# A change to a kernel

A Trainium2 kernel in raw Bass. Each change is traced through the code before it is run; then its result is given, and at the end why.

## The inputs

The reference program's inputs, by name, type and shape:

~~~text
x: float32 [4, 256, 256]
itok_BxS_13_99985: int32 [4, 256]
ctx_2048: float32 [4, 256, 256]
L0_ffn_gate_cp: float32 [2033]
L0_ffn_up_cp: float32 [2033]
L0_ffn_down_cp: float32 [2033]
L1_xattn_Wq: float32 [256, 256]
L1_xattn_bq: float32 [256]
L1_xattn_Wkv: float32 [256, 512]
L1_xattn_bkv: float32 [512]
L1_xattn_Wp: float32 [256, 256]
L1_xattn_bp: float32 [256]
L1_ffn_sw1: float32 [128, 256]
L1_ffn_swg: float32 [128, 256]
L1_ffn_sw2: float32 [256, 128]
L1_ffn_rw1: float32 [16, 128, 64]
L1_ffn_rwg: float32 [16, 128, 64]
L1_ffn_rw2: float32 [16, 64, 128]
L1_ffn_Wg: float32 [16, 256]
L1_ffn_Wdown: float32 [64, 256]
L1_ffn_Wup: float32 [256, 64]
L1_ffn_biases: float32 [16]
~~~

## The kernel

This version passes the check below. Parts that the changes do not touch are left out, as marked.

~~~python
import math
from contextlib import ExitStack
import numpy as np
import concourse.bass as bass
from concourse import mybir
FP32, FP32R, BF16 = mybir.dt.float32, mybir.dt.float32r, mybir.dt.bfloat16
I32, U16, U8 = mybir.dt.int32, mybir.dt.uint16, mybir.dt.uint8
ACT, ALU, AX = mybir.ActivationFunctionType, mybir.AluOpType, mybir.AxisListType
P = 128
T, D = 1024, 256
NT, NK = T // P, D // P
HALF = 512
NE0 = 4
VOCAB = 12500
INTER = 1024
NC = INTER // P
NCP = int(INTER * D / 128.9)
# ... lines 18 to 22 left out
RING = 4
def spline_tables():
    n = T * D
    t = np.linspace(0.0, NCP - 1.0, n, dtype=np.float64)
    seg = np.clip(np.floor(t).astype(np.int64), 0, NCP - 2).reshape(INTER, 2, P)
    step = (NCP - 1.0) / (n - 1)
    i = np.arange(INTER)
    first = 127 * (i // 64) + 2 * (i % 64)
    cr = 0.5 * np.array([[0, -1, 2, -1], [2, 0, -5, 3], [0, 1, 4, -3], [0, 0, -1, 1]], np.float64)
    a = np.zeros((4, 4, 2, 2, INTER))
    for c in range(2):
        middle = (256.0 * i + 128.0 * c + 63.5) * step
        for side in range(2):
            g = middle - (first - 1 + c + side)
            for q in range(4):
# ... lines 38 to 52 stand in the diff
    return b.astype(np.uint32).view(np.float32)
class Chain:
    def __init__(self, eng, sem):
        self.eng, self.sem, self.n, self.loop = eng, sem, 0, 0
# ... lines 57 to 66 left out
def schedule():
    order = [("norm", 0, n) for n in range(4)]
    order += [("z", j) for j in range(3)] + [("spline", 0)]
    for j in range(16):
# ... lines 71 to 73 left out
        if 1 + j < 12:
            order.append(("spline", 1 + j))
# ... lines 76 to 88 left out
BANKS = {"spline": 2, "gu": 2, "y": 0}
ORDER = schedule()
FIRST, _n = {}, 0
for _entry in ORDER:
    FIRST[_entry] = _n
# ... lines 94 to 96 left out
KV = range(FIRST[("key", 0)], FIRST[("key", 0)] + 8)
ATTENTION = ORDER.index(("query", 3)) + 1
def drained(n):
    return n + 1 if n < KV[0] else n + 1 - len(KV)
def build(nc, x, ident, ctx_t, tok, cpw, table, stacked, upper, wq, bq, wkv, bkv, bv_t, wp, bp,
# ... lines 102 to 104 left out
    wrow = nc.dram_tensor("router_rows", (NE, T), FP32, kind="Internal").ap()
    es = ExitStack()
    with es:
        limit = nc.sbuf_usable_end
        at = {"": (nc.sbuf_base + 63) // 64 * 64}
        def place(region, name, shape, dt):
            size = int(np.prod(shape[1:])) * {FP32: 4, FP32R: 4, I32: 4, BF16: 2, U16: 2, U8: 1}[dt]
            offset = at[region]
            at[region] = offset + (size + 63) // 64 * 64
            assert at[region] <= limit, (name, at[region], limit)
            return nc.alloc_sbuf_tensor_at(name, shape, dt, offset=offset)
# ... lines 116 to 119 left out
        hh = place("", "hh", [P, NK, T], FP32R)
        hl = place("", "hl", [P, NK, T], FP32R)
        idf = place("", "idf", [P, P], FP32)
        idb = place("", "idb", [P, P], BF16)
        NH = 3
        gate_s = [place("", f"gate_s{n}", [P, HALF], FP32) for n in range(NH)]
        prod = [place("", f"prod{n}", [P, HALF], FP32) for n in range(NH)]
        ph = [place("", f"ph{n}", [P, HALF], FP32R) for n in range(NH)]
        pl = [place("", f"pl{n}", [P, HALF], FP32R) for n in range(NH)]
# ... lines 129 to 139 left out
        base = at[""]
        at["A"] = base
        ch = place("A", "ch", [P, NK, T], FP32R)
        cl = place("A", "cl", [P, NK, T], FP32R)
        wkvh = place("A", "wkvh", [P, NK, 2 * D], FP32R)
        wkvl = place("A", "wkvl", [P, NK, 2 * D], FP32R)
        w3h = [place("A", f"w3h{m}", [P, NK, T], FP32R) for m in range(2)]
        w3l = [place("A", f"w3l{m}", [P, NK, T], FP32R) for m in range(2)]
        at["S"] = at["A"]
        dnh = place("A", "dnh", [P, NC, D], FP32R)
        dnl = place("A", "dnl", [P, NC, D], FP32R)
# ... lines 151 to 166 stand in the diff
        ks = place("K", "ks", [P, NT * HEADS], FP32)
        krs = place("K", "krs", [P, NT * HEADS], FP32)
        vround = place("K", "vround", [P, NK, T], BF16)
        at["B"] = base
# ... lines 171 to 178 left out
        qT = [place("B", f"qT{n}", [P, T], BF16) for n in range(2)]
        kT = [place("B", f"kT{n}", [P, T], BF16) for n in range(2)]
        pu = [place("B", f"pu{n}", [P, T], U16) for n in range(4)]
        pT = [place("B", f"pT{n}", [P, T], BF16) for n in range(4)]
# ... lines 183 to 188 left out
        at["C"] = at["B"]
# ... lines 190 to 219 left out
        at["D"] = base
        xlh = place("D", "xlh", [P, T], FP32R)
        xll = place("D", "xll", [P, T], FP32R)
# ... lines 223 to 227 left out
        wT = place("D", "wT", [NE, T], FP32)
        wb = [place("D", f"wb{n}", [P, T], FP32) for n in range(2)]
        sq = [place("D", f"sq{n}", [P, HALF], FP32)[:, :] for n in range(4)]
        hp = [place("D", f"hp{n}", [P, HALF], FP32)[:, :] for n in range(4)]
        eh = [place("D", f"eh{n}", [P, HALF], FP32R)[:, :] for n in range(4)]
        el = [place("D", f"el{n}", [P, HALF], FP32R)[:, :] for n in range(4)]
        (ah, sh_h), (al, sh_l), res = (hh[:, 0, :], hh[:, 1, :]), (hl[:, 0, :], hl[:, 1, :]), xn
        assert at["D"] <= at["B"], (at["D"], at["B"])
        psum = es.enter_context(nc.psum_tensor("psum", [P, 8, HALF], FP32))
        bank = [psum[:, n, :] for n in range(8)]
        scores = [psum[:, 2 * n:2 * n + 2, :].rearrange("p b k -> p (b k)") for n in range(3)]
# ... lines 239 to 250 stand in the diff
            "o_high", "moe_high", "moe_low", "e1_low", "latent_high", "latent_low",
            "probs", "weights", "squared", "scaled", "expert_high", "expert_low", "expert_sum",
            "acc_high", "acc_low", "res_ready")}
        block = es.enter_context(nc.Block())
        def half(ap, n):
            return ap[:, n * HALF:(n + 1) * HALF]
        def plain(ap):
# ... lines 258 to 264 stand in the diff
        tile_slot = [(1 + t + (t > 5)) % 3 for t in range(NT)]
        prep_slot = (1 + 6) % 3
        assert (NT + 1) % 3 == 0
        PAIR_STEPS = 2 * (NT + 2)
# ... lines 269 to 282 left out
        def _(sp):
            def load(dst, src, name):
                sp.dma_start(dst, src).then_inc(S[name], 16)
            def row(v, n):
                return v.rearrange("(a d) -> a d", a=1).broadcast_to((P, n))
            for n in range(2):
# ... lines 289 to 305 stand in the diff
            load(wpraw[:, :, :], wp.rearrange("(k p) n -> p k n", p=P), "moe_in")
            load(bpb[:, :], row(bp, D), "moe_in")
            load(swraw[:, :, 0, :], swg_t.rearrange("(k p) n -> p k n", p=P), "moe_in")
            load(swraw[:, :, 1, :], sw1_t.rearrange("(k p) n -> p k n", p=P), "moe_in")
            load(s2raw[:, :], sw2_t, "moe_in")
            load(wgraw[:, :, :], wg_t.rearrange("(k p) n -> p k n", p=P), "moe_in")
            for n in range(2):
                load(wdraw[:, :, n * LAT:(n + 1) * LAT], wdown_t.rearrange("(k p) n -> p k n", p=P), "moe_in")
                load(wuraw[n * LAT:(n + 1) * LAT, :], wup_t, "moe_in")
            load(biasb[:, :], row(biases, NE), "moe_in")
            load(e2raw[:, :, :], rw2_t, "moe_in")
            for n in range(2):
                for m, w in ((0, rwg_t), (1, rw1_t)):
                    load(e1raw[n * LAT:(n + 1) * LAT, :, m, :], w, "e1_in")
            sp.wait_ge(S["drained"], drained(FIRST[("wturn", 1)]))
            sp.dma_start(wrow, wT[:, :]).then_inc(S["wrow_out"], 16)
            sp.wait_ge(S["wrow_out"], 16)
            def spread(e, n, first):
                if not first:
                    sp.wait_ge(S["scaled"], 2 * (e - 1))
                sp.dma_start(wb[n][:, :], wrow[bass.ds(e, 1), :].broadcast_to((P, T))).then_inc(S[f"wb_in{n}"], 16)
            spread(0, 0, True)
            spread(1, 1, True)
            with sp.Fori(1, NE // 2) as i:
                spread(2 * i, 0, False)
                spread(2 * i + 1, 1, False)
            for n in range(4):
                sp.wait_ge(S["res_ready"], n + 1)
                sp.dma_start(out_v[:, 2 * n:2 * n + 2, :], res[:, 2 * n:2 * n + 2, :]).then_inc(S["out_done"], 16)
            sp.wait_ge(S["out_done"], 64)
# ... lines 336 to 375 stand in the diff
                                       bk[:, :].unsqueeze(1).broadcast_to((P, NT, D)),
                                       ALU.add).then_inc(S["k_biased"], 1)
            kg = kraw[:, :, :].rearrange("p t (h d) -> p (t h) d", d=HD)
            for step, factor in ((1, krs), (2, ks)):
                pool.wait_ge(S["k_scales"], step)
                pool.tensor_tensor(kg, kg, factor[:, :].unsqueeze(2).broadcast_to((P, NT * HEADS, HD)),
                                   ALU.mult).then_inc(S["k_steps"], 1)
# ... lines 383 to 387 left out
            for n in range(2):
                pool.memset(xq[n][:, :, :], 0.0).then_inc(S["zeroed"], 1)
                pool.memset(xk[n][:, :, :], 0.0).then_inc(S["zeroed"], 1)
            pool.memset(qint[:, :, D:], 0.0).then_inc(S["zeroed"], 1)
# ... lines 392 to 398 stand in the diff
                if not first:
                    pool.wait_ge(S["prepped"], h - 1)
                    pool.wait_ge(S["exped"], 8 * (h - 1))
                pool.tensor_copy(xq[n][:, :, 0:3 * HD].rearrange("p t (r d) -> p t r d", r=3),
                                 qint[:, :, bass.ds(h * HD, HD)].unsqueeze(2)
                                 .broadcast_to((P, NT, 3, HD))).then_inc(S["built"], 1)
# ... lines 405 to 411 left out
            pool.wait_ge(S["moe_in"], MOE_LOADS)
            pool.tensor_tensor(X[:, :, :], X[:, :, :], bpb[:, :].unsqueeze(1).broadcast_to((P, NT, D)),
                               ALU.add).then_inc(S["bp_added"], 1)
            def low(dst_ap, raw, high, n, name):
                pool.wait_ge(S["moe_high"], n)
                pool.tensor_tensor(dst_ap, raw, plain(high), ALU.subtract).then_inc(S[name], 1)
            low(wpl[:, :, :], wpraw[:, :, :], wph[:, :, :], 1, "moe_low")
            low(swl[:, :, :, :].rearrange("p k m n -> p (k m n)"), swraw[:, :, :, :].rearrange("p k m n -> p (k m n)"),
                swh[:, :, :, :].rearrange("p k m n -> p (k m n)"), 2, "moe_low")
            low(s2l[:, :], s2raw[:, :], s2h[:, :], 3, "moe_low")
            low(wgl[:, :, :], wgraw[:, :, :], wgh[:, :, :], 4, "moe_low")
            low(wdl[:, :, :], wdraw[:, :, :], wdh[:, :, :], 5, "moe_low")
            low(wul[:, :], wuraw[:, :], wuh[:, :], 6, "moe_low")
            low(e2[:, :, 1, :], e2raw[:, :, :], e2[:, :, 0, :], 7, "moe_low")
# ... lines 426 to 428 left out
            for g in range(4):
                rows = e1[LAT:P, 4 * g:4 * g + 4, :, :].rearrange("p e m n -> p (e m n)")
                low(rows, e1raw[LAT:P, 4 * g:4 * g + 4, :, :].rearrange("p e m n -> p (e m n)"), rows, 8 + g, "e1_low")
# ... lines 432 to 436 left out
            def scale(k, e, u, first):
                if u % 2 == 0:
                    pool.wait_ge(S[f"wb_in{u // 2}"], 8 * (e - u // 2) + 16)
                pool.wait_ge(S["drained"], drained(MOE0) + 2 * k + 1)
                pool.tensor_tensor(hp[u], hp[u], half(wb[u // 2][:, :], u % 2), ALU.mult).then_inc(S["scaled"], 1)
            expert_halves(pool, scale)
        @block.scalar
        def _(act):
            def copy(o, i, name, **k):
                act.activation(o, i, ACT.Copy, **k).then_inc(S[name], 1)
# ... lines 447 to 459 stand in the diff
                act.wait_ge(S["drained"], product_done(j))
                if j >= NH:
                    act.wait_ge(S["low_ready"], j - NH + 1)
                    act.wait_ge(S["summed"], j - NH + 1)
                copy(ph[j % NH][:, :], prod[j % NH][:, :], "high_ready")
            def root(layer):
                act.wait_ge(S["variance"], layer + 1)
                if layer == 0:
                    act.wait_ge(S["zeroed"], 1)
                act.activation(std[:, :], mv[:, :, 1], ACT.Sqrt, bias=eps[:, :]).then_inc(S["std_ready"], 1)
            def gates(j, n, func):
                act.wait_ge(S["filled"], n + 1)
                if j >= NH:
                    act.wait_ge(S["drained"], product_done(j - NH))
                act.activation(gate_s[j % NH][:, :], bank[n % RING], func).then_inc(S["activated"], 1)
            def norm_highs(entry):
                n, q = FIRST[entry], entry[2]
                act.wait_ge(S["filled"], n + 1)
                copy(half(hh[:, q % 2, :], q // 2), bank[n % RING], "norm_high")
            root(0)
            controls(0)
            for entry in ORDER[:ATTENTION]:
                kind, n = entry[0], FIRST[entry]
                if kind == "norm":
                    layer, q = entry[1:]
                    if q == 0 and layer:
                        root(layer)
                        if layer == 2:
                            act.wait_ge(S["wq_in"], 32)
                            copy(wqh[:, :, :], wqraw[:, :, :], "wq_high")
                    norm_highs(entry)
                elif kind in ("z", "gu"):
                    j = entry[1]
                    gates(j, n, ACT.Silu)
                    if 0 < j < 16:
                        highs(j - 1)
                    if j >= 15:
# ... lines 497 to 509 stand in the diff
                        act.wait_ge(S["mask_ready"], 3)
                    copy(*piece(k, True), "piece_high")
                    if k == 2:
                        act.wait_ge(S["wkv_in"], 48)
                        copy(wkvh[:, :, :], wkvraw[:, :, :], "wkv_high")
                elif kind in ("key", "value"):
                    q = entry[1]
# ... lines 517 to 523 stand in the diff
                        act.activation(half(vt[:, q // 2, :], q % 2), bank[n % RING], ACT.Identity,
                                       bias=bv[:, q // 2:q // 2 + 1]).then_inc(S["kv_plain"], 1)
            act.wait_ge(S["moe_in"], MOE_LOADS)
            copy(wph[:, :, :], wpraw[:, :, :], "moe_high")
            copy(swh[:, :, :, :].rearrange("p k m n -> p (k m n)"), swraw[:, :, :, :].rearrange("p k m n -> p (k m n)"),
                 "moe_high")
            copy(s2h[:, :], s2raw[:, :], "moe_high")
            copy(wgh[:, :, :], wgraw[:, :, :], "moe_high")
            copy(wdh[:, :, :], wdraw[:, :, :], "moe_high")
            copy(wuh[:, :], wuraw[:, :], "moe_high")
            copy(e2[:, :, 0, :], e2raw[:, :, :], "moe_high")
            def key_turn(h, n):
                act.wait_ge(S["prepped"], h + 1)
                copy(kT[n][:, :], bank[2 * prep_slot + 1].bitcast(BF16), "kT_ready")
# ... lines 538 to 551 left out
            def evac_scalar(g, t, fresh):
# ... lines 553 to 555 left out
                copy(pT[t % 4][:, :], turned.bitcast(U16), "evac_a")
            act.wait_ge(S["prepped"], 1)
            copy(kT[0][:, :], bank[2 * prep_slot + 1].bitcast(BF16), "kT_ready")
            head_scalar(0, 0, True, 0)
            act.wait_ge(S["e1_in"], 64)
            for g in range(4):
                copy(e1[:, 4 * g:4 * g + 4, :, :].rearrange("p e m n -> p (e m n)"),
# ... lines 563 to 568 left out
            for q in range(4):
                n = FIRST[("oturn", q)]
                act.wait_ge(S["filled"], n + 1)
                copy(half(hh[:, q % 2, :], q // 2), bank[n % RING], "o_high", scale=sv[:, q % 2:q % 2 + 1])
# ... lines 573 to 576 left out
            for q in range(2):
                n = FIRST[("latent", q)]
                act.wait_ge(S["filled"], n + 1)
                copy(half(xlh[:, :], q), bank[n % RING], "latent_high")
            n = FIRST[("router", 0)]
            act.wait_ge(S["filled"], n + 1)
            act.activation(prob[:, :, :].rearrange("p t e -> p (t e)"), bank[n % RING][:, 0:P], ACT.Sigmoid)\
               .then_inc(S["probs"], 1)
            for q in range(2):
# ... lines 586 to 588 left out
                act.activation(gate_s[j % NH][:, :], gate_s[j % NH][:, :], ACT.Square).then_inc(S["squared"], 1)
            act.wait_ge(S["filled"], FIRST[("gu", 33)] + 2)
            for q in range(2):
                act.wait_ge(S["drained"], drained(FIRST[("gu", 32 + q)] + 1))
                copy(half(sh_h, q), prod[(32 + q) % NH][:, :], "high_ready")
            def rectify(k, u, first):
                act.wait_ge(S["filled"], MOE0 + 2 * k + 1)
                if not first:
                    act.wait_ge(S["drained"], drained(MOE0) + 2 * (k - 4) + 1)
                act.activation(sq[u], bank[(MOE0 + 2 * u) % RING], ACT.Relu).then_inc(S["act_own"], 1)
# ... lines 599 to 615 left out
        def _(dve):
            own = Chain(dve, S["vec_own"])
            def sub(o, a, b, name, k=1):
                dve.tensor_tensor(o, plain(a), plain(b), ALU.subtract).then_inc(S[name], k)
            def norm(layer):
                if layer == 0:
                    dve.wait_ge(S["x_in"], 32)
# ... lines 623 to 630 left out
                for t in range(NT):
                    dve.tensor_scalar(xn[:, t, :], X[:, t, :], mv[:, t, 0:1], rstd[:, t:t + 1],
                                      ALU.subtract, ALU.mult).then_inc(S["norm_ready"], 1)
            def norm_lows(entry):
                n, (layer, q) = FIRST[entry], entry[1:]
                dve.wait_ge(S["norm_high"], 4 * layer + q + 1)
                sub(half(hl[:, q % 2, :], q // 2), bank[n % RING], half(hh[:, q % 2, :], q // 2), "drained")
            def product(j, n, b):
                if j < 16:
                    dve.wait_ge(S["masked"], j + 1)
                elif j < 32:
                    dve.wait_ge(S["activated"], j + 1)
                    dve.wait_ge(S["filled"], n + 2)
                else:
                    dve.wait_ge(S["squared"], j - 31)
                    dve.wait_ge(S["filled"], n + 2)
                if j >= NH:
                    dve.wait_ge(S["high_ready"], j - NH + 1)
                    dve.wait_ge(S["low_ready"], j - NH + 1)
                dve.tensor_tensor(prod[j % NH][:, :], gate_s[j % NH][:, :], bank[b % RING],
                                  ALU.mult).then_inc(S["drained"], 1 + b - n)
            def lows(j):
                dve.wait_ge(S["high_ready"], j + 1)
                if j >= NH:
                    dve.wait_ge(S["summed"], j - NH + 1)
                sub(pl[j % NH][:, :], prod[j % NH][:, :], ph[j % NH][:, :], "low_ready")
# ... lines 657 to 664 left out
            def masks():
                dve.wait_ge(S["tok_in"], 16)
# ... lines 667 to 669 left out
                own.wait()
                dve.tensor_scalar(mask[0][:, :], mask[1][:, :], -1.0, 1.0, ALU.mult, ALU.add).then_inc(S["mask_ready"], 1)
                dve.wait_ge(S["mask_ready"], 1)
                for e in range(1, NE0 - 1):
# ... lines 674 to 683 stand in the diff
                dve.wait_ge(S["k_biased"], 1)
                own.link(dve.tensor_reduce(kmax[:, :], kg, AX.X, ALU.max, apply_absolute_value=True))
                own.link(dve.tensor_scalar(ks[:, :], kmax[:, :], 1.0 / 127.0, 1e-8, ALU.mult, ALU.max))
                dve.reciprocal(krs[:, :], ks[:, :]).then_inc(S["k_scales"], 1)
# ... lines 688 to 690 left out
                own.link(dve.tensor_scalar(sv[:, :], sv[:, :], 1.0 / 127.0, 1e-8, ALU.mult, ALU.max))
# ... lines 692 to 696 left out
                for part in range(3):
                    if part < NK:
                        k = part
                        own.link(dve.tensor_scalar(vt[:, k, :], vt[:, k, :], rsv[:, k:k + 1], MAGIC, ALU.mult, ALU.add))
# ... lines 701 to 706 left out
            dve.wait_ge(S["ctx_high"], 1)
            sub(cl[:, :, :], craw[:, :, :], ch[:, :, :], "ctx_low")
            kv = key_value_steps()
            for entry in ORDER[:ATTENTION]:
                kind, n = entry[0], FIRST[entry]
                if kind == "norm":
                    layer, q = entry[1:]
                    if q == 0 and layer:
                        add_sums(layer - 1)
                        norm(layer)
                        if layer == 2:
                            dve.wait_ge(S["wq_high"], 1)
                            sub(wql[:, :, :], wqraw[:, :, :], wqh[:, :, :], "wq_low")
                    norm_lows(entry)
                    if q == 3 and layer == 0:
                        masks()
# ... lines 723 to 731 stand in the diff
                    j = entry[1]
                    product(j, n, n + 1)
                    lows(j)
                    next(kv, None)
                elif kind == "spline":
# ... lines 737 to 752 stand in the diff
                elif kind == "vturn":
                    k = entry[1]
                    if k == 0:
                        for _ in kv:
                            pass
                    dve.wait_ge(S["filled"], n + 1)
                    dve.tensor_copy(vint[:, :, k * P:(k + 1) * P],
                                    bank[n % RING].bitcast(BF16).rearrange("p (t d) -> p t d", t=NT))\
                       .then_inc(S["drained"], 1)
                elif kind == "query":
                    q = entry[1]
                    t2 = slice(2 * q, 2 * q + 2)
                    qf = qraw[:, t2, :].rearrange("p t d -> p (t d)")
# ... lines 766 to 772 stand in the diff
                    dve.wait_ge(S["drained"], drained(n))
                    own.link(dve.tensor_reduce(qmax[:, t2, :], qg.rearrange("p (t h) d -> p t h d", t=2),
                                               AX.X, ALU.max, apply_absolute_value=True))
                    own.link(dve.tensor_scalar(qs[:, t2, 0:HEADS], qmax[:, t2, :], 0.25 / 127.0, 1e-8, ALU.mult, ALU.max))
                    own.mark(dve.tensor_scalar(nqs[:, t2, 0:HEADS], qs[:, t2, 0:HEADS], -1.0, None, ALU.mult))
                    own.link(dve.reciprocal(qrs[:, t2, :], qs[:, t2, 0:HEADS]))
                    own.link(dve.tensor_scalar(qrs[:, t2, :], qrs[:, t2, :], 0.25, None, ALU.mult))
                    own.link(dve.tensor_tensor(qg, qg, qrs[:, t2, :].rearrange("p t h -> p (t h)").unsqueeze(2)
                                               .broadcast_to((P, 2 * HEADS, HD)), ALU.mult))
# ... lines 782 to 792 left out
            def head_output(h, n):
                dve.wait_ge(S["mix_done"], 8 * h + 8)
                dve.tensor_tensor(O[:, :, bass.ds(h * HD, HD)], mixed.rearrange("p (t d) -> p t d", t=NT),
                                  rz[n][:, :].unsqueeze(2).broadcast_to((P, NT, HD)), ALU.mult).then_inc(S["head_out"], 1)
            def head_vector(h, n, first, g0):
                begin = first and n == 0
                dve.wait_ge(S["built"], 4 * h + 4)
                for t in range(NT):
# ... lines 801 to 812 left out
                    dve.tensor_scalar(smax[t % 4][:, 1:2], smax[t % 4][:, 0:1], nqsh[n][:, t:t + 1], LOG255,
                                      ALU.mult, ALU.add).then_inc(S["maxed"], 1)
# ... lines 815 to 834 left out
            for q in range(4):
                n = FIRST[("oturn", q)]
                dve.wait_ge(S["o_high"], q + 1)
                dve.scalar_tensor_tensor(half(hl[:, q % 2, :], q // 2), bank[n % RING], sv[:, q % 2:q % 2 + 1],
                                         plain(half(hh[:, q % 2, :], q // 2)), ALU.mult, ALU.subtract).then_inc(S["drained"], 1)
            dve.wait_ge(S["bp_added"], 1)
            for q in range(4):
                n = FIRST[("proj", q)]
                dve.wait_ge(S["filled"], n + 1)
                o = X[:, 2 * q:2 * q + 2, :].rearrange("p t d -> p (t d)")
                dve.tensor_tensor(o, o, bank[n % RING], ALU.add).then_inc(S["drained"], 1)
            dve.wait_ge(S["drained"], drained(FIRST[("proj", 3)]))
# ... lines 847 to 849 left out
            for q in range(2):
                n = FIRST[("latent", q)]
                dve.wait_ge(S["latent_high"], q + 1)
                sub(half(xll[:, :], q), bank[n % RING], half(xlh[:, :], q), "drained")
            def stage_in(e, n, first):
                if not first:
                    dve.wait_ge(S["filled"], MOE0 + 4 * (e - 1))
# ... lines 857 to 881 left out
            dve.tensor_tensor(prob[:, :, :], prob[:, :, :], psum8[:, :].unsqueeze(2).broadcast_to((P, NT, NE)),
                              ALU.mult).then_inc(S["drained"], 1)
# ... lines 884 to 890 left out
            for q in range(2):
                n = FIRST[("wturn", q)]
                dve.wait_ge(S["filled"], n + 1)
                dve.tensor_copy(half(wT[:, :], q), bank[n % RING][0:NE, :]).then_inc(S["drained"], 1)
            def hidden(k, u, first):
                dve.wait_ge(S["squared"], 2 + k + 1)
                dve.wait_ge(S["filled"], MOE0 + 2 * k + 2)
# ... lines 898 to 900 left out
                dve.tensor_tensor(hp[u], sq[u], bank[(MOE0 + 2 * u + 1) % RING], ALU.mult).then_inc(S["drained"], 2)
# ... lines 902 to 920 left out
            for q in range(4):
                dve.wait_ge(S["filled"], FINAL0 + q + 1)
                o = (slice(None), slice(2 * q, 2 * q + 2), slice(None))
                dve.tensor_tensor(res[o].rearrange("p t d -> p (t d)"), X[o].rearrange("p t d -> p (t d)"),
                                  bank[(FINAL0 + q) % RING], ALU.add).then_inc(S["res_ready"], 1)
        @block.tensor
        def _(pe):
            def free(n, count=1):
                for b in range(n, n + count):
                    if b >= RING:
# ... lines 931 to 933 left out
                        else:
                            pe.wait_ge(S["drained"], drained(last))
# ... lines 936 to 944 left out
            def normal(k, h):
                return both(hh, hl, ALL, k, cols(h * HALF, HALF))
            def norm_turns(entry, src):
                n, q = FIRST[entry], entry[-1]
                free(n)
                k, h = q % 2, q // 2
                for t in range(4):
                    mm = pe.transpose(bank[n % RING][:, t * P:(t + 1) * P], src[:, 4 * h + t, k * P:(k + 1) * P], idf[:, :])
                mm.then_inc(S["filled"], 1)
            def projected(n, o_lhs, o_rhs, extra=None):
                free(n)
                for t in range(2):
                    o = bank[n % RING][:, t * D:(t + 1) * D]
                    for k in range(NK):
                        mm = mm3(o, o_lhs(k, t), o_rhs(k), k == 0, k == NK - 1)
                mm.then_inc(S["filled"], 1)
# ... lines 961 to 968 left out
            def hidden_parts(j):
                return lambda t: both(ph[j % NH], pl[j % NH], ALL, cols(t * P))
            pe.wait_ge(S["ident_in"], 16)
            for entry in ORDER[:ATTENTION]:
                kind, n = entry[0], FIRST[entry]
# ... lines 974 to 977 left out
                elif kind == "z":
# ... lines 979 to 982 left out
                    if j < 2:
                        pe.wait_ge(S["drained"], drained(FIRST[("norm", 0, 2 * h + 1)]))
                    free(n)
                    for k in range(NK):
                        mm = mm3(bank[n % RING], both(ch, cl, ALL, k, cols(e * D + f * P)), normal(k, h), k == 0, k == 1)
                    mm.then_inc(S["filled"], 1)
                elif kind == "y":
                    j = entry[1]
                    if j < 16:
                        e, f = j // 4, j // 2 % 2
                        sums(j, hidden_parts(j), both(ch, cl, ALL, f, cols(e * D, D)), j < 2, j >= 14)
# ... lines 994 to 1006 stand in the diff
                    for m in range(2):
                        for k in range(NK):
                            mm = mm3(bank[(n + m) % RING], both(w3h[m], w3l[m], ALL, k, cols(c * P)), normal(k, h), k == 0, k == 1)
                        mm.then_inc(S["filled"], 1)
                elif kind == "spline":
# ... lines 1012 to 1022 stand in the diff
                    if q == 0:
                        pe.wait_ge(S["wkv_low"], 1)
                    projected(n, lambda k, t: both(ch, cl, ALL, k, cols((2 * q + t) * P)),
                              lambda k: both(wkvh, wkvl, ALL, k, cols(0, D)))
                elif kind == "value":
                    q = entry[1]
                    free(n)
                    for k in range(NK):
                        mm = mm3(bank[n % RING], both(wkvh, wkvl, ALL, k, cols(D + q // 2 * P)),
                                 both(ch, cl, ALL, k, cols(q % 2 * HALF, HALF)), k == 0, k == 1)
                    mm.then_inc(S["filled"], 1)
                elif kind == "vturn":
# ... lines 1035 to 1037 left out
                    pe.wait_ge(S["identb"], 1)
                    for t in range(NT):
                        mm = pe.transpose(bank[n % RING].bitcast(BF16)[:, t * P:(t + 1) * P],
                                          vround[:, k, t * P:(t + 1) * P], idb[:, :])
                    mm.then_inc(S["filled"], 1)
                elif kind == "query":
# ... lines 1044 to 1046 left out
                    if q % 2 == 0:
                        pe.wait_ge(S["drained"], drained(FIRST[("norm", 2, q + 1)]))
# ... lines 1049 to 1098 left out
            pe.wait_ge(S["drained"], drained(FIRST[("query", 3)]))
# ... lines 1100 to 1117 left out
            for q in range(4):
                n = FIRST[("proj", q)]
                if q % 2 == 0:
                    pe.wait_ge(S["drained"], drained(FIRST[("oturn", q + 1)]))
# ... lines 1122 to 1125 left out
            for h in range(2):
                n = FIRST[("latent", h)]
                pe.wait_ge(S["drained"], drained(FIRST[("norm", 3, 2 * h + 1)]))
# ... lines 1129 to 1131 left out
                mm.then_inc(S["filled"], 1)
            n = FIRST[("router", 0)]
            free(n)
            for t in range(NT):
                for k in range(NK):
                    mm = mm3(bank[n % RING][:, t * NE:(t + 1) * NE], both(hh, hl, ALL, k, cols(t * P)), both(wgh, wgl, ALL, k),
                             k == 0, k == 1)
            mm.then_inc(S["filled"], 1)
            for h in range(2):
                n = FIRST[("gu", 32 + h)]
                free(n, 2)
                for m in range(2):
                    for k in range(NK):
                        mm = mm3(bank[(n + m) % RING], both(swh, swl, ALL, k, m), normal(k, h), k == 0, k == 1)
                    mm.then_inc(S["filled"], 1)
            for q in range(2):
                n = FIRST[("wturn", q)]
                free(n)
                pe.wait_ge(S["drained"], drained(FIRST[("router", 0)]))
                for t in range(4):
                    mm = pe.transpose(bank[n % RING][0:NE, t * P:(t + 1) * P], prob[:, 4 * q + t, :], idf[:, :])
                mm.then_inc(S["filled"], 1)
            def gates_ups(k, e, u, first):
                if u % 2 == 0:
                    pe.wait_ge(S["stage_in"], e + 1)
                for m in range(2):
                    pe.wait_ge(S["drained"], drained(MOE0) + 2 * k + m - RING)
                    o = bank[(MOE0 + 2 * u + m) % RING]
                    pe.matmul(o, e1s[u // 2][:, m, :], half(xlh[:, :], u % 2), start=True, stop=False)
                    pe.matmul(o, e1s[u // 2][:, m, :], half(xll[:, :], u % 2), start=False, stop=True).then_inc(S["filled"], 1)
# ... lines 1162 to 1177 left out
            for q in range(4):
                n = FINAL0 + q
                pe.wait_ge(S["drained"], drained(n - RING))
                for t in range(2):
                    tile = cols((2 * q + t) * P)
                    o = bank[n % RING][:, t * D:(t + 1) * D]
                    mm3(o, both(sh_h, sh_l, ALL, tile), both(s2h, s2l, ALL), True, False)
                    mm = mm3(o, both(ah, al, ALL, tile), both(wuh, wul, ALL), False, True)
                mm.then_inc(S["filled"], 1)
def kernel(**inputs):
    import concourse.bacc as bacc
    from concourse.bass_utils import run_bass_kernel_spmd as run
    a = {k: np.asarray(v) for k, v in inputs.items()}
    turned = lambda v: np.ascontiguousarray(np.swapaxes(v, -1, -2))
# ... lines 1192 to 1199 stand in the diff
        "x": np.ascontiguousarray(a["x"].reshape(T, D)),
        "ident": np.eye(P, dtype=np.float32),
        "ctx_t": turned(a["ctx_2048"].reshape(T, D)),
        "tok": np.ascontiguousarray(a["itok_BxS_13_99985"].reshape(T)),
        "cpw": cpw, "table": table, "stacked": stacked, "upper": np.ascontiguousarray(upper),
        "wq": a["L1_xattn_Wq"], "bq": a["L1_xattn_bq"], "wkv": a["L1_xattn_Wkv"], "bkv": a["L1_xattn_bkv"],
        "bv_t": turned(a["L1_xattn_bkv"][D:].reshape(NK, P)),
# ... lines 1207 to 1215 left out
    out = nc.dram_tensor("out", (T, D), FP32, kind="ExternalOutput").ap()
    build(nc, out=out, **args)
    r = run(nc, [{f"in_{n}": v for n, v in arrays.items()}], core_ids=[0])
    return r.results[0]["out"].reshape(a["x"].shape)
~~~

## The check

Each version is built for the chip and then run in the instruction-level simulator with its race detector on. The run must end, and the outputs must be finite and agree with the reference within bounds. A version can fail by a data race, a semaphore race, a deadlock, NaN or inf, wrong values, a read of memory that it has not written, or a refusal by the build. The simulator fills memory that was never written with NaN and refuses most reads of bytes that still belong to an earlier tile.

## Change 1, to the kernel above

~~~diff
--- before.py
+++ after.py
@@ -38,15 +38,19 @@
                 for p in range(q, 4):
                     a[:, q, side, c] += cr[:, p, None] * math.comb(p, q) * g ** (p - q)
     u = ((np.arange(P) - 63.5) * step)[None, :] ** np.arange(4)[:, None]
-    u16 = np.tile(u, (4, 1)).astype(np.float32)
-    high = round_12(u16)
+    high = round_12(np.tile(u, (4, 1)).astype(np.float32))
     low = round_12((np.tile(u, (4, 1)) - high).astype(np.float32))
-    stacked = np.zeros((P, P), np.float32)
-    stacked[0:16], stacked[16:32], stacked[32:48], stacked[48:64] = high, low, high, low
+    stacked = np.zeros((2, 2, 2, 16, P), np.float32)
+    by_side = np.zeros((P, 2, P), np.float32)
+    for side in range(2):
+        stacked[:] = 0.0
+        stacked[:, side, 0], stacked[:, side, 1] = high, low
+        by_side[:, side] = stacked.reshape(P, P)
     upper = (seg - (first[:, None, None] - 1 + np.arange(2)[None, :, None])).transpose(2, 1, 0)
     assert upper.min() == 0 and upper.max() == 1
-    table = np.tile(a.reshape(16, 4, INTER), (4, 1, 1)).astype(np.float32)
-    return table, stacked, upper.astype(np.int32)
+    by_row = a.reshape(16, 2, 2, INTER).transpose(1, 0, 2, 3)
+    table = np.broadcast_to(by_row[None, :, None], (2, 2, 2, 16, 2, INTER)).reshape(P, 2, INTER).astype(np.float32)
+    return table, by_side, upper.astype(np.int32)
 def round_12(x):
     b = x.view(np.uint32).astype(np.uint64)
     b = (b + 0x7FF + ((b >> 12) & 1)) & 0xFFFFF000
@@ -151,16 +155,15 @@
         craw = place("S", "craw", [P, NK, T], FP32)
         wkvraw = place("S", "wkvraw", [P, NK, 2 * D], FP32)
         toki = place("S", "toki", [P, T], I32)
-        wraw = [place("A", f"wraw{n}", [P, HALF], FP32) for n in range(2)]
         side = place("A", "side", [P, 2, T], I32)
-        u_raw = prod[NH - 1][:, 0:P]
-        u_r = place("A", "u_r", [P, P], FP32R)
+        u_raw = prod[NH - 1][:, 0:2 * P]
+        u_r = place("A", "u_r", [P, 2, P], FP32R)
         mask = [place("A", f"mask{e}", [P, T], BF16) for e in range(NE0)]
         at["K"] = at["A"]
-        cps = place("A", "cps", [64, 3, T], FP32)
-        tab = place("A", "tab", [64, 4, T], FP32)
-        df = [place("A", f"df{n}", [64, HALF], FP32) for n in range(2)]
-        dst = [place("A", f"dst{n}", [P, HALF], FP32R) for n in range(4)]
+        cps = [place("A", f"cps{n}", [P, 2, T], FP32) for n in range(2)]
+        tab = place("A", "tab", [P, 2, T], FP32)
+        df = [place("A", f"df{n}", [P, HALF], FP32) for n in range(2)]
+        dst = [place("A", f"dst{n}", [P, HALF], FP32R) for n in range(2)]
         kraw = place("K", "kraw", [P, NT, D], FP32)
         vt = place("K", "vt", [P, NK, T], FP32)
         kmax = place("K", "kmax", [P, NT * HEADS], FP32)
@@ -239,12 +242,12 @@
         turned = bank[6].bitcast(BF16)
         mixed = bank[7][:, 0:P]
         S = {n: sem(n) for n in (
-            "x_in", "ident_in", "identb", "ctx_in", "tok_in", "cp_in", "tab_in", "side_in", "wkv_in", "wq_in", "moe_in",
+            "x_in", "ident_in", "identb", "ctx_in", "tok_in", "cp_in0", "cp_in1", "cp_in2", "tab_in", "side_in", "wkv_in", "wq_in", "moe_in",
             "e1_in", "wrow_out", "wb_in0", "wb_in1", "stage_in", "stage_out", "out_done",
             "zeroed", "filled", "drained", "vec_own", "act_own", "summed", "residual",
             "variance", "std_ready", "norm_ready", "norm_high", "ctx_high", "ctx_low", "mask_ready",
             "activated", "masked", "high_ready", "low_ready",
-            "control", "control_high", "control_low", "piece_raw", "piece_high", "piece_low",
+            "control", "control_high", "control_low", "selected", "piece_high",
             "kv_plain", "k_biased", "k_scales", "k_steps", "k_ready", "v_round", "wkv_high", "wkv_low",
             "wq_high", "wq_low", "bp_added", "q_ready", "built", "prepped", "qT_ready", "kT_ready",
             "scored", "maxed", "exped", "turn_done", "evac_v", "evac_a", "mix_done", "head_out",
@@ -258,7 +261,7 @@
             return ap.bitcast(FP32) if ap.dtype == FP32R else ap
         def piece(k, high):
             m, c, h = k // 4, k // 2 % 2, k % 2
-            raw = wraw[k % 2][:, :]
+            raw = bank[FIRST[("spline", k)] % RING]
             if m < 2:
                 return half((w3h if high else w3l)[m][:, c, :], h), raw
             return (dnh if high else dnl)[:, c::2, h * P:(h + 1) * P], raw.rearrange("p (x q) -> p q x", q=4)
@@ -289,17 +292,17 @@
                 load(X[:, 4 * n:4 * n + 4, :], x_v[:, 4 * n:4 * n + 4, :], "x_in")
             load(craw[:, :, :], ctx_t.rearrange("(k p) t -> p k t", p=P), "ctx_in")
             load(idf[:, :], ident, "ident_in")
-            load(u_raw, stacked, "tab_in")
+            load(u_raw, stacked.rearrange("k s p -> k (s p)"), "tab_in")
             load(tab[:, :, :], table, "tab_in")
-            load(cps[:, :, :], cpw[0], "cp_in")
+            load(cps[0][:, :, :], cpw[0], "cp_in0")
             load(toki[:, :], row(tok, T), "tok_in")
             load(side[:, :, :], upper, "side_in")
             load(wkvraw[:, :, :], wkv.rearrange("(k p) n -> p k n", p=P), "wkv_in")
             load(bk[:, :], row(bkv[0:D], D), "wkv_in")
             load(bv[:, :], bv_t, "wkv_in")
-            for m in range(1, 3):
-                sp.wait_ge(S["control"], 8 * m)
-                load(cps[:, :, :], cpw[m], "cp_in")
+            load(cps[1][:, :, :], cpw[1], "cp_in1")
+            sp.wait_ge(S["control"], 4)
+            load(cps[0][:, :, :], cpw[2], "cp_in2")
             sp.wait_ge(S["residual"], 2)
             load(wqraw[:, :, :], wq.rearrange("(k p) n -> p k n", p=P), "wq_in")
             load(bqb[:, :], row(bq, D), "wq_in")
@@ -336,40 +339,31 @@
         @block.gpsimd
         def _(pool):
             pool.memset(eps[:, :], EPS).then_inc(S["zeroed"], 1)
-            pool.wait_ge(S["zeroed"], 1)
-            for n in range(4):
-                pool.memset(dst[n][64:P, :].bitcast(FP32), 0.0).then_inc(S["zeroed"], 1)
             pool.wait_ge(S["ident_in"], 16)
-            pool.wait_ge(S["zeroed"], 5)
             pool.tensor_copy(idb[:, :], idf[:, :]).then_inc(S["identb"], 1)
             def control(k):
                 m, c, h = k // 4, k // 2 % 2, k % 2
                 if k == 0:
                     pool.wait_ge(S["tab_in"], 32)
                 if k % 4 == 0:
-                    pool.wait_ge(S["cp_in"], 16 * (m + 1))
-                for s in range(2):
-                    n = 2 * k + s
-                    if n >= 2:
-                        pool.wait_ge(S["control_low"], n - 1)
-                    pool.tensor_tensor(df[n % 2][:, :], half(tab[:, 2 * s + c, :], h),
-                                       half(cps[:, c + s, :], h), ALU.mult).then_inc(S["control"], 1)
-            pool.wait_ge(S["identb"], 1)
+                    pool.wait_ge(S[f"cp_in{m}"], 16)
+                if k >= 2:
+                    pool.wait_ge(S["control_low"], k - 1)
+                pool.tensor_tensor(df[k % 2][:, :], half(tab[:, c, :], h), half(cps[m % 2][:, c, :], h),
+                                   ALU.mult).then_inc(S["control"], 1)
             control(0)
+            control(1)
             for entry in ORDER[:ATTENTION]:
                 if entry[0] == "z":
                     j = entry[1]
                     if j == 0:
                         pool.wait_ge(S["mask_ready"], 3)
                     pool.wait_ge(S["activated"], j + 1)
-                    pool.wait_ge(S["control"], 2 * (1 + max(0, min(11, j - 2))))
                     pool.tensor_tensor(gate_s[j % NH][:, :], gate_s[j % NH][:, :],
                                        half(mask[j // 4][:, :], j % 2), ALU.mult).then_inc(S["masked"], 1)
-                elif entry[0] == "spline" and entry[1] + 1 < 12:
-                    pool.wait_ge(S["masked"], min(16, 3 + entry[1]))
-                    control(entry[1] + 1)
+                elif entry[0] == "spline" and entry[1] + 2 < 12:
+                    control(entry[1] + 2)
                 elif entry == ("norm", 1, 0):
-                    pool.wait_ge(S["control"], 24)
                     pool.wait_ge(S["kv_plain"], 4)
                     pool.wait_ge(S["wkv_in"], 48)
                     pool.tensor_tensor(kraw[:, :, :], kraw[:, :, :],
@@ -392,7 +386,7 @@
             pool.memset(kparts[:, :, :, D:], 0.0).then_inc(S["zeroed"], 1)
             pool.memset(qs[:, :, HEADS:], 0.0).then_inc(S["zeroed"], 1)
             pool.memset(nqs[:, :, HEADS:], 0.0).then_inc(S["zeroed"], 1)
-            pool.wait_ge(S["zeroed"], 13)
+            pool.wait_ge(S["zeroed"], 9)
             pool.wait_ge(S["k_ready"], 3)
             pool.wait_ge(S["q_ready"], 4)
             def head(h, n, first):
@@ -447,13 +441,12 @@
             act.wait_ge(S["ctx_in"], 16)
             copy(ch[:, :, :], craw[:, :, :], "ctx_high")
             act.wait_ge(S["tab_in"], 32)
-            copy(u_r[:, :], u_raw, "ctx_high")
+            copy(u_r[:, :, :].rearrange("p s n -> p (s n)"), u_raw, "ctx_high")
             def controls(k):
-                for n in (2 * k, 2 * k + 1):
-                    act.wait_ge(S["control"], n + 1)
-                    if n >= 4:
-                        act.wait_ge(S["filled"], FIRST[("spline", k - 2)] + 2)
-                    copy(dst[n % 4][0:64, :], df[n % 2][:, :], "control_high")
+                act.wait_ge(S["control"], k + 1)
+                if k >= 2:
+                    act.wait_ge(S["filled"], FIRST[("spline", k - 2)] + 2)
+                copy(dst[k % 2][:, :], df[k % 2][:, :], "control_high")
             def product_done(j):
                 return drained(FIRST[("z", j)] if j < 16 else FIRST[("gu", j)] + 1)
             def highs(j):
@@ -497,13 +490,9 @@
                         highs(j)
                 elif kind == "spline":
                     k = entry[1]
-                    act.wait_ge(S["filled"], n + 1)
-                    if k >= 2:
-                        act.wait_ge(S["piece_low"], k - 1)
-                    copy(wraw[k % 2][:, :], bank[n % RING], "piece_raw")
                     if k + 1 < 12:
                         controls(k + 1)
-                    act.wait_ge(S["drained"], drained(n + 1))
+                    act.wait_ge(S["selected"], k + 1)
                     if k == 8:
                         act.wait_ge(S["ctx_low"], 1)
                         act.wait_ge(S["wkv_low"], 1)
@@ -517,7 +506,7 @@
                     act.wait_ge(S["filled"], n + 1)
                     if kind == "key":
                         if q == 0:
-                            act.wait_ge(S["control_low"], 24)
+                            act.wait_ge(S["control_low"], 12)
                             act.wait_ge(S["filled"], FIRST[("spline", 11)] + 2)
                         copy(kraw[:, 2 * q:2 * q + 2, :].rearrange("p t d -> p (t d)"), bank[n % RING], "kv_plain")
                     else:
@@ -674,10 +663,9 @@
                     sub(mask[e][:, :], mask[e][:, :], mask[e + 1][:, :], "mask_ready")
                     dve.wait_ge(S["mask_ready"], 1 + e)
             def control_lows(k):
-                for n in (2 * k, 2 * k + 1):
-                    dve.wait_ge(S["control_high"], n + 1)
-                    d = dst[n % 4][32:64, :]
-                    sub(d, df[n % 2][32:64, :], d, "control_low")
+                dve.wait_ge(S["control_high"], k + 1)
+                d = dst[k % 2][P // 2:, :]
+                sub(d, df[k % 2][P // 2:, :], d, "control_low")
             def key_value_steps():
                 kg = kraw[:, :, :].rearrange("p t (h d) -> p (t h) d", d=HD)
                 kf = kraw[:, :, :].rearrange("p t d -> p (t d)")
@@ -723,9 +711,9 @@
                         control_lows(0)
                 elif kind == "z":
                     j = entry[1]
-                    product(j, n, n)
                     if j:
                         lows(j - 1)
+                    product(j, n, n)
                     if j == 15:
                         lows(j)
                 elif kind == "gu":
@@ -737,16 +725,15 @@
                     k = entry[1]
                     if k == 0:
                         dve.wait_ge(S["side_in"], 16)
-                    dve.wait_ge(S["piece_raw"], k + 1)
                     dve.wait_ge(S["filled"], n + 2)
                     c, h = k // 2 % 2, k % 2
-                    dve.copy_predicated(wraw[k % 2][:, :], half(side[:, c, :], h),
-                                        bank[(n + 1) % RING]).then_inc(S["drained"], 2)
+                    dve.copy_predicated(bank[n % RING], half(side[:, c, :], h),
+                                        bank[(n + 1) % RING]).then_inc(S["selected"], 1)
                     if k + 1 < 12:
                         control_lows(k + 1)
                     dve.wait_ge(S["piece_high"], k + 1)
                     o, raw = piece(k, False)
-                    sub(o, raw, piece(k, True)[0], "piece_low")
+                    sub(o, raw, piece(k, True)[0], "drained", 2)
                     if k == 2:
                         dve.wait_ge(S["wkv_high"], 1)
                         sub(wkvl[:, :, :], wkvraw[:, :, :], wkvh[:, :, :], "wkv_low")
@@ -766,7 +753,7 @@
                     qg = qraw[:, t2, :].rearrange("p t (h d) -> p (t h) d", d=HD)
                     if q == 0:
                         dve.wait_ge(S["wq_in"], 32)
-                        dve.wait_ge(S["zeroed"], 13)
+                        dve.wait_ge(S["zeroed"], 9)
                     dve.wait_ge(S["filled"], n + 1)
                     dve.tensor_tensor(qraw[:, t2, :], bank[n % RING].rearrange("p (t d) -> p t d", t=2),
                                       bqb[:, :].unsqueeze(1).broadcast_to((P, 2, D)), ALU.add).then_inc(S["drained"], 1)
@@ -994,13 +981,13 @@
                     else:
                         if j == 16:
                             pe.wait_ge(S["residual"], 1)
-                            pe.wait_ge(S["piece_low"], 12)
+                            pe.wait_ge(S["drained"], drained(FIRST[("spline", 11)] + 1))
                         sums(j, hidden_parts(j), both(dnh, dnl, ALL, (j - 16) // 2), j < 18, j >= 30)
                 elif kind == "gu":
                     j = entry[1]
                     c, h = (j - 16) // 2, j % 2
                     if j == 16:
-                        pe.wait_ge(S["piece_low"], 8)
+                        pe.wait_ge(S["drained"], drained(FIRST[("spline", 7)] + 1))
                     if j < 18:
                         pe.wait_ge(S["drained"], drained(FIRST[("norm", 1, 2 * h + 1)]))
                     free(n, 2)
@@ -1012,11 +999,10 @@
                     k = entry[1]
                     if k == 0:
                         pe.wait_ge(S["ctx_high"], 2)
-                        pe.wait_ge(S["zeroed"], 5)
                     free(n, 2)
+                    pe.wait_ge(S["control_low"], k + 1)
                     for s in range(2):
-                        pe.wait_ge(S["control_low"], 2 * k + s + 1)
-                        pe.matmul(bank[(n + s) % RING], u_r[:, :], dst[(2 * k + s) % 4][:, :],
+                        pe.matmul(bank[(n + s) % RING], u_r[:, s, :], dst[k % 2][:, :],
                                   start=True, stop=True).then_inc(S["filled"], 1)
                 elif kind == "key":
                     q = entry[1]
@@ -1192,8 +1178,8 @@
     by_input = lambda v: np.ascontiguousarray(v.transpose(2, 0, 1))
     table, stacked, upper = spline_tables()
     i = np.arange(INTER)
-    k = np.arange(64) % 16 // 4
-    at = (127 * (i // 64) + 2 * (i % 64))[None, None, :] + (np.arange(3) - 1)[None, :, None] + (k - 1)[:, None, None]
+    side, k = np.arange(P)[:, None, None] // 32 % 2, np.arange(P)[:, None, None] % 16 // 4
+    at = (127 * (i // 64) + 2 * (i % 64))[None, None, :] + np.arange(2)[None, :, None] + side - 1 + k - 1
     at = np.clip(at, 0, NCP - 1)
     cpw = np.stack([a[f"L0_ffn_{m}_cp"][at] for m in ("gate", "up", "down")])
     arrays = {
~~~

### Trace

1. The hunks in order.
- Tables: `by_side` (P,2,P), `table` (P,2,INTER); previously 64 live rows.
- Places: `wraw` goes, `u_r` and `u_raw` double, `cps` becomes two [P,2,T], `tab` [P,2,T], `df` gets 128 partitions, `dst` two buffers.
- Semaphores: `cp_in0..2` and `selected` replace `cp_in`, `piece_raw`, `piece_low`.
- `piece`: raw becomes PSUM bank `FIRST[("spline", k)] % RING`.
- SP: loads, one wait `control >= 4`.
- Pool: no `dst` memsets, one multiply per control, several waits removed, `zeroed` 13 to 9.
- ACT: one copy per control, no raw evacuation, wait on `selected`.
- DVE: one low per control, `lows(j - 1)` before `product`, predicated copy into PSUM, `drained` 2 moved to the low subtract.
- PE: `drained` replaces `piece_low`; both matmuls use `dst[k % 2]`.
- Host: `at` for 128 rows.

2. Do the rows agree? In `stacked[:, side, 0]`, row = 64a + 32·side + 16·hl + r. `table` broadcasts (side,16,c) to the same order. Host `side` is row // 32 % 2 and `k` is row % 16 // 4. The old index was first + (c+s-1) + (k-1); the new one is first + c + side - 1 + k - 1, the same. `a.reshape(16, 2, 2, INTER)` gives r = 4k+q, matching `u` tiled by q. Row 37: side 1, hl 0, r 5, k 1, q 1. Row 117 = 64+32+16+5 has the same r, low of u, low of d. All four high/low products remain, and the other side meets exact zeros in `by_side`. Values agree.

3. Shapes: (2,2,2,16,2,INTER) reshapes to (128,2,1024) and matches `tab`. `cpw[m]` is (128,2,1024) and matches `cps[n]`. The stacked load gives 256 columns and `prod[2]` has 512. `dst` was zeroed at 64..127 because only 64 rows were written; now ACT writes all 128, so the removed memsets leave nothing unwritten.

4. Space: `wraw` -4096, `u_r` +512, `cps` 12288 to 16384, `tab` 16384 to 8192, `dst` 8192 to 4096. Region A ends 11776 bytes lower. K starts 3584 lower, at base+91136. `kraw` falls on `cps[0]`, `vt` on `cps[1]`, and the small statistics and `vround` begin on `tab`. Can ACT write `kraw` early? Key 0 waits `control_low >= 12`, behind `control_high` 12, behind `control` 12; so every Pool read is done and `cp_in2` has landed. It also waits for spline 11's matmuls. Region B starts at `base`, but its first members are in left-out lines, so where its members lie against K cannot be formed.

5. Pool: `control(0)` and `control(1)` run unguarded into `df[0]`, `df[1]`. At spline 0, `control(2)` waits `control_low >= 1`: DVE has read `df[0]`, after ACT's copy of it. Middle: `control(6)` at spline 4 waits 5, made by `control_lows(4)` at DVE spline 3. Last: `control(11)` at spline 9 waits 10. All are earlier entries, so there is no cycle.

6. Do removed Pool waits guard data? The z multiply touches `gate_s` and `mask`; `control` touches `df`, `tab`, `cps`. They are disjoint. The Trainium skill warns that consecutive Pool instructions are no barrier between Q7 cores, but none of these reads another's output. `norm 1,0` lost `control >= 24` yet keeps `kv_plain >= 4`, which follows step 4's wait.

7. SP: `cps[0]` is overwritten after `control >= 4`, i.e. controls 0..3, exactly m = 0. m = 1 reads `cps[1]`. `control(8)` waits `cp_in2 >= 16`. `control(3)` needs `control_low` 2, from DVE spline 0; all inputs for that (`tab`, `side`, `tok` among them) are loaded before SP's wait. Each `cp_in` has a single DMA, so no in-flight transfers share a count.

8. `dst`: ACT `controls(k)`, k >= 2, waits `filled` FIRST(spline k-2)+2, so both readers of `dst[k % 2]` are finished. DVE overwrites partitions 64..127 after `control_high >= k+1`; both inputs start at 64. PE waits `control_low >= k+1` before both matmuls. For k = 0 and 1 each buffer is fresh. `controls(11)` at spline 10 waits spline 9's fill. Sound.

9. PSUM selection. Spline 0 has slots 7 and 8, banks 3 and 0. DVE waits `filled >= 9`, writes bank 3 under the mask in SBUF with data from bank 0, and posts `selected` 1. One listed tensor input is in PSUM and the output is fp32; the skill's one-PSUM-input and 4-byte-write rules hold for these. Whether predication internally reads the destination as an input the Trainium skill does not say, which leaves a small doubt.

10. Is the same-engine read-after-write covered? The skill says DVE order does not make it safe. The low subtract waits `piece_high >= k+1`, whose ACT copy waited `selected >= k+1`. The chain covers it. It also separates the ACT read of bank 3 from both DVE accesses; in between DVE runs only `control_lows`, in SBUF. PE reuse of either bank hangs on `drained`, now posted by the last reader. The subtract has one PSUM operand and one SBUF operand. For m = 2 the view is [P,4,128], the same as `dnh[:, c::2, ...]`.

11. `drained` totals stay 2 per spline and come in DVE order. PE's gu 16 waits through spline 7's second slot, implying all eight w3 lows; y 16 waits through spline 11. These slots precede KV, so `drained(n) = n+1` is right. Highs precede lows by `piece_high`.

12. Does the swap in z deadlock? At z0 there is no `lows`. At z1, `lows(0)` waits `high_ready` 1; ACT at z1 runs `gates(1)` then `highs(0)`, needing product 0 only. At z7, `lows(6)` needs `high_ready` 7 and `summed` 4, i.e. y3. ACT's `highs(6)` needs product 6; `gates(7)` needs product 4. Neither needs product 7. The exact place of y3 is in left-out lines, but `lows` and ACT's `highs` already wait for it, and y3 itself needs nothing later than lows 3. At z15: lows 14, product 15, lows 15 match ACT's highs 14 and 15.

13. Does spline deadlock? DVE at spline k waits for ACT's `piece_high`; ACT first runs `controls(k+1)`, needing `control` k+2, issued by Pool at spline k-1 (or at the start for k = 0), then `selected` from DVE's earlier line. ACT at k = 8 waits `ctx_low`, `wkv_low` (spline 2) and `mask_ready` 3, all earlier. It closes.

14. `zeroed`: eps 1, xq/xk 4, qint 1, kparts 1, qs 1, nqs 1 gives 9. Both changed waits say 9. `u_raw` in `prod[2]` is read by ACT before `gates(2)`, and product 2 waits `masked` 3, which follows `activated` 3; ACT's queue is strict FIFO.

15. Weighing: no fault on any printed line. The riskiest new access is the predicated write into the spline's own bank followed by two readers; `act.wait_ge(S["selected"], k + 1)` with DVE's `piece_high` wait closes it. Residual doubt is the operand legality of that write and the unseen B layout. The forecast is a pass.

Verdict before the run: it passes the check (chance of passing: 85 in 100).

### Result

The version passed the check.

## Why change 1 passed

A near version failed with a semaphore race:

~~~text
SemaphoreRace: Pool (I-290) waits for semaphore $105 cp_in >= 16, which can be met by SP (I-212) (incremented it to 16) and also by SP (I-218) (incremented it to 32): on hardware the wait may pass after either.
~~~

From that version to this one:

~~~diff
--- before.py
+++ after.py
@@ -243,5 +243,5 @@
         mixed = bank[7][:, 0:P]
         S = {n: sem(n) for n in (
-            "x_in", "ident_in", "identb", "ctx_in", "tok_in", "cp_in", "tab_in", "side_in", "wkv_in", "wq_in", "moe_in",
+            "x_in", "ident_in", "identb", "ctx_in", "tok_in", "cp_in0", "cp_in1", "cp_in2", "tab_in", "side_in", "wkv_in", "wq_in", "moe_in",
             "e1_in", "wrow_out", "wb_in0", "wb_in1", "stage_in", "stage_out", "out_done",
             "zeroed", "filled", "drained", "vec_own", "act_own", "summed", "residual",
@@ -295,5 +295,5 @@
             load(u_raw, stacked.rearrange("k s p -> k (s p)"), "tab_in")
             load(tab[:, :, :], table, "tab_in")
-            load(cps[0][:, :, :], cpw[0], "cp_in")
+            load(cps[0][:, :, :], cpw[0], "cp_in0")
             load(toki[:, :], row(tok, T), "tok_in")
             load(side[:, :, :], upper, "side_in")
@@ -301,7 +301,7 @@
             load(bk[:, :], row(bkv[0:D], D), "wkv_in")
             load(bv[:, :], bv_t, "wkv_in")
-            load(cps[1][:, :, :], cpw[1], "cp_in")
+            load(cps[1][:, :, :], cpw[1], "cp_in1")
             sp.wait_ge(S["control"], 4)
-            load(cps[0][:, :, :], cpw[2], "cp_in")
+            load(cps[0][:, :, :], cpw[2], "cp_in2")
             sp.wait_ge(S["residual"], 2)
             load(wqraw[:, :, :], wq.rearrange("(k p) n -> p k n", p=P), "wq_in")
@@ -347,5 +347,5 @@
                     pool.wait_ge(S["tab_in"], 32)
                 if k % 4 == 0:
-                    pool.wait_ge(S["cp_in"], 16 * (m + 1))
+                    pool.wait_ge(S[f"cp_in{m}"], 16)
                 if k >= 2:
                     pool.wait_ge(S["control_low"], k - 1)
~~~

The place most easily broken is the control-point load. The old kernel had one buffer `cps` and held each later load behind `sp.wait_ge(S["control"], 8 * m)`, so Pool had already passed the previous `cp_in` wait before the next load was issued.

This version issues `cpw[1]` into `cps[1]` with no wait, so the loads of `cpw[0]` and `cpw[1]` can be in flight together. In the near version both increment `cp_in`. The message says that Pool's wait for 16 (`pool.wait_ge(S["cp_in"], 16 * (m + 1))` at m = 0) can be met by I-212 or by I-218, likely those two loads. Pool could then multiply by a `cps[0]` that has not fully landed.

The rule is in the message and in the Trainium skill's DMA page: two DMAs in flight on one semaphore can fill each other's count, so a load needs its own semaphore when a wait counts it without the other. The hazard is therefore real on trn2.

`pool.wait_ge(S[f"cp_in{m}"], 16)` now has exactly one load behind each name. The third load would have the same fault on a shared name, since `control >= 4` does not imply that the `cpw[1]` load landed (not run). `sp.wait_ge(S["control"], 4)` keeps it from overwriting `cps[0]` before controls 0 to 3 finish.

The trace in hindsight. The forecast was right. Step 7 decided it: "Each `cp_in` has a single DMA, so no in-flight transfers share a count", together with `control >= 4` covering the four m = 0 controls. The closing step ranked the predicated PSUM write as riskier, though the near version failed on the loads.

The recounts hold: region A shrinks by 11776 bytes, K starts at base+91136, spline 0 uses banks 3 and 0, and `zeroed` reaches 9.

Step 12 rests on the left-out placement and body of y3, and step 11 on the left-out schedule. The pass settles for the checker the doubts about the predicated write's operands and the unseen B layout; neither was run on a chip.

To carry over. When a change double-buffers a DMA destination and drops the wait that spaced its loads, check that loads which can now be in flight together do not increment the same semaphore, unless each wait on it counts them all, and that the reuse of a buffer still waits for its last reader.
